# A change to a kernel

A Trainium2 kernel in raw Bass. Each change is traced through the code before it is run; then its result is given, and at the end why.

## The inputs

The reference program's inputs, by name, type and shape:

~~~text
L0_attn_x: float32 [16, 512, 128]
L0_attn_Wq: float32 [128, 128]
L0_attn_Wk: float32 [128, 128]
L0_attn_Wv: float32 [128, 128]
L0_attn_Wproj: float32 [128, 128]
L0_attn_lambda_q1: float32 [4]
L0_attn_lambda_k1: float32 [4]
L0_attn_lambda_q2: float32 [4]
L0_attn_lambda_k2: float32 [4]
L0_ffn_ln1_w: float32 [128]
L0_ffn_ln2_w: float32 [128]
L0_ffn_Wq: float32 [128, 128]
L0_ffn_Wk: float32 [128, 32]
L0_ffn_Wv: float32 [128, 32]
L0_ffn_Wo: float32 [128, 128]
L0_ffn_Wr: float32 [128, 8]
L0_ffn_Wg: float32 [8, 128, 256]
L0_ffn_Wu: float32 [8, 128, 256]
L0_ffn_Wd: float32 [8, 256, 128]
L1_attn_Wq: float32 [8, 128, 128]
L1_attn_bq: float32 [8, 128]
L1_attn_Wk: float32 [8, 128, 128]
L1_attn_bk: float32 [8, 128]
L1_attn_Wv: float32 [8, 128, 128]
L1_attn_bv: float32 [8, 128]
L1_attn_Wo: float32 [8, 128, 128]
L1_attn_bo: float32 [8, 128]
L1_attn_ln1_s: float32 [8, 128]
L1_attn_ln1_b: float32 [8, 128]
L1_attn_W1: float32 [8, 128, 512]
L1_attn_b1: float32 [8, 512]
L1_attn_W2: float32 [8, 512, 128]
L1_attn_b2: float32 [8, 128]
L1_attn_ln2_s: float32 [8, 128]
L1_attn_ln2_b: float32 [8, 128]
L1_ffn_fast_b: float32 [16, 16]
L1_ffn_w_fc: float32 [512, 128]
L1_ffn_w_proj: float32 [128, 512]
L1_ffn_u: float32 [512, 16]
L1_ffn_v: float32 [16, 128]
L1_ffn_gate: float32 []
~~~

## The kernel

This version passes the check below. Parts that the changes do not touch are left out, as marked.

~~~python
from contextlib import ExitStack
import concourse.bass as bass
from concourse import mybir
F32 = mybir.dt.float32
BF16 = mybir.dt.bfloat16
F32R = mybir.dt.float32r
ALU = mybir.AluOpType
ACT = mybir.ActivationFunctionType
AX = mybir.AxisListType
P = 128
SEQ = 512
NT = SEQ // P
# ... lines 13 to 18 left out
LN_EPS = 1e-5
OFF_DIAG = {0: (512, 384), 2: (896, 128), 1: (1024, 256)}
HEAD_COLS = 1280
E = 8
REGION = 16 * SEQ + SEQ
TILES = 39
SPARE = 7
# ... lines 26 to 37 stand in the diff
    RING = 5
    BUF = 3
# ... lines 40 to 47 left out
    with ExitStack() as ctx:
        def sb(name, shape, dt=F32):
            return ctx.enter_context(nc.sbuf_tensor("ga_" + name, shape, dt))
        def sem(name):
            own.append(nc.alloc_semaphore(name="ga_" + name))
            return own[-1]
# ... lines 54 to 59 left out
        xn = sb("xn", [P, NT, P])
# ... lines 61 to 77 left out
        mT = sb("mT", [48, SEQ], BF16)
        oT = sb("oT", [P, SEQ])
# ... lines 80 to 115 stand in the diff
        S = ctx.enter_context(nc.psum_tensor("ga_S", [P, 6, 512], F32))
        O = ctx.enter_context(nc.psum_tensor("ga_O", [P, 512], F32))
        M = ctx.enter_context(nc.psum_tensor("ga_M", [P, 512], F32))
# ... lines 119 to 126 left out
        xT_filled = sem("xT_filled")
# ... lines 128 to 165 left out
        clipped = sem("clipped")
        squared = sem("squared")
        row_ready = sem("row_ready")
        h_turned = sem("h_turned")
        h_copied = sem("h_copied")
        logits_filled = sem("logits_filled")
        logits_taken = sem("logits_taken")
        sel_ready = sem("sel_ready")
        ranks_filled = sem("ranks_filled")
        ranks_taken = sem("ranks_taken")
        slots_ready = sem("slots_ready")
        scattered = [sem("scattered0"), sem("scattered1")]
# ... lines 178 to 185 stand in the diff
            return 0 <= c < NB
        def score_banks(u):
# ... lines 188 to 192 left out
        def pe_program(pe):
# ... lines 194 to 265 left out
            def turn_h(r):
                bank_free()
                pe.wait_ge(row_ready, r + 1)
                for t in range(NT):
                    last = pe.transpose(M[:, t * P:(t + 1) * P], rows[:, r % 2, t, 0:P],
                                        C["ident"][:, :])
                last.then_inc(h_turned, 1)
                taken[0] = (h_copied, r + 1)
            def route(r):
                bank_free()
                for t in range(NT):
                    last = pe.matmul(M[:, t * E:(t + 1) * E], hT[:, t * P:(t + 1) * P], wr[:, :],
                                     start=(t == 0), stop=(t == NT - 1), skip_group_check=True)
                last.then_inc(logits_filled, 1)
                taken[0] = (logits_taken, r + 1)
            def rank(r):
                bank_free()
                pe.wait_ge(sel_ready, r + 1)
                pe.matmul(M[:, 0:NT * E], matsb[:, 0, :], sel[:, :, :], start=True, stop=False,
                          skip_group_check=True)
                for t in range(1, NT):
                    pe.matmul(M[:, t * E:NT * E], matsb[:, 1, :], sel[:, 0:NT - t, :], start=False,
                              stop=False, skip_group_check=True)
                for t in range(NT):
                    last = pe.matmul(M[:, NT * E:NT * E + E], matsb[:, 1, :], sel[:, t, :],
                                     start=False, stop=(t == NT - 1), skip_group_check=True)
                last.then_inc(ranks_filled, 1)
                taken[0] = (ranks_taken, r + 1)
# ... lines 294 to 372 left out
            project_q(1)
# ... lines 374 to 380 stand in the diff
                    m = 8 * b + s + 1 + AHEAD
# ... lines 382 to 439 left out
        def act_program(act):
# ... lines 441 to 473 left out
            def squares(p):
                act.wait_ge(clipped, p + 1)
                if p:
                    act.wait_ge(row_ready, p)
                for t in range(NT):
                    last = act.activation(junk[:, t, :], tile_of(H, p, t), ACT.Square,
                                          accum_out=ss[:, t:t + 1])
                last.then_inc(squared, 1)
            def copy_h(r):
                act.wait_ge(h_turned, r + 1)
                if r:
                    act.wait_ge(logits_filled, r)
                act.activation(hT[:, :], M[:, :], ACT.Copy).then_inc(h_copied, 1)
# ... lines 487 to 509 left out
            def ratios(r):
                act.wait_ge(gap_ready, r + 1)
                if r >= 2:
                    act.wait_ge(scattered[r % 2], 16 * 2 * NT * (r // 2))
# ... lines 514 to 520 stand in the diff
                    attending = 0 <= n < 8 * NB
# ... lines 522 to 545 left out
                    if s == 5 and exists(c3):
# ... lines 547 to 553 stand in the diff
                pool.wait_ge(stats_ready, c)
                pool.tensor_tensor(rstd[:, 0, :], mv[:, :, 1], C["ln_eps"][:, :], ALU.add)
                pool.drain()
                pool.tensor_tensor(rstd[:, 0, :], rstd[:, 0, :], C["half"][:, 0:NT], ALU.pow)
# ... lines 558 to 564 left out
                pool.tensor_tensor(rstd[:, 1, :], rstd[:, 1, :], C["half"][:, 0:NT], ALU.pow)
# ... lines 566 to 596 left out
            def clip(p):
                pool.wait_ge(sum_done, p + 1)
                h = H[:, 4 * p:4 * p + 4, :]
                pool.tensor_scalar(h, h, 100.0, -100.0, ALU.min, ALU.max).then_inc(clipped, 1)
            def make_rows(p):
                pool.wait_ge(squared, p + 1)
                pool.tensor_scalar(ss[:, :], ss[:, :], 1.0 / P, LN_EPS, ALU.mult, ALU.add)
                pool.drain()
                pool.tensor_tensor(ss[:, :], ss[:, :], C["half"][:, 0:NT], ALU.pow)
                pool.drain()
                if p >= 2:
                    pool.wait_ge(h_turned, p - 1)
                    pool.wait_ge(scattered[p % 2], 16 * 2 * NT * (p // 2))
                pool.tensor_scalar(rows[:, p % 2, :, P], token[:, :], float(SEQ * p), None, ALU.add)
                pool.tensor_tensor(rows[:, p % 2, :, 0:P], H[:, 4 * p:4 * p + 4, :],
                                   ss[:, :].unsqueeze(2).to_broadcast([P, NT, P]), ALU.mult
                                   ).then_inc(row_ready, 1)
            def weigh_rows(r):
                pool.wait_ge(ratio_ready, r + 1)
                pool.tensor_scalar(weight[:, :], ratio[:, r % 2, :], 1.0, None, ALU.add)
                pool.drain()
                pool.wait_ge(row_ready, r + 1)
                pool.tensor_tensor(rows[:, r % 2, :, P + 1], weight[:, :], minus_one[:, :], ALU.pow
                                   ).then_inc(weighted, 1)
            def scatter(r, j, tiles):
                done = 16 * 2 * NT * (r // 2)
                if j == 0:
# ... lines 624 to 631 stand in the diff
                                       float(NTOK), None, ALU.add)
                    pool.tensor_tensor(rows[:, r % 2, :, P + 1], rows[:, r % 2, :, P + 1],
                                       ratio[:, r % 2, :], ALU.mult)
                    pool.drain()
# ... lines 636 to 642 stand in the diff
            pool.memset(blank[:, 0:P], 0.0)
            pool.memset(blank[:, P:P + 1], 2.0 * NTOK)
            pool.memset(blank[:, P + 1:ROW], 0.0)
            pool.memset(minus_one[:, :], -1.0)
            pool.drain()
# ... lines 648 to 654 stand in the diff
                        rotate(c2)
# ... lines 656 to 658 left out
                    if s == 3 and 2 <= c3 < NB:
                        scales(c3)
# ... lines 661 to 676 stand in the diff
                    v.wait_ge(h_ready, c)
                for t in range(NT):
                    v.bn_stats(stats[:, t, :], tile_of(XT, c, t))
# ... lines 680 to 770 left out
            def choose(r):
# ... lines 772 to 792 left out
                v.tensor_tensor(sel[:, :, :], one[:, 0, :, :], one[:, 1, :, :], ALU.add
                                ).then_inc(sel_ready, 1)
            def place(r):
                v.wait_ge(ranks_filled, r + 1)
                v.tensor_tensor(pos[:, :, :], M[:, 0:NT * E].rearrange("p (t e) -> p t e", t=NT),
                                run[:, :].unsqueeze(1).to_broadcast([P, NT, E]), ALU.add)
                v.drain()
                v.tensor_tensor(run[:, :], run[:, :], M[:, NT * E:NT * E + E], ALU.add
                                ).then_inc(ranks_taken, 1)
                for j in range(2):
                    v.tensor_tensor(one[:, j, :, :], one[:, j, :, :], pos[:, :, :], ALU.mult)
                v.drain()
                v.tensor_reduce(slotf[:, :, :], one[:, :, :, :], AX.X, ALU.add)
                v.drain()
# ... lines 807 to 848 stand in the diff
                v.tensor_tensor(plan[:, 0, :], tile_no, plan[:, 0, :], ALU.subtract)
                v.drain()
                v.tensor_scalar(plan[:, 0, :], plan[:, 0, :], float(SEQ), None, ALU.mult)
                v.drain()
# ... lines 853 to 861 stand in the diff
            measure(1)
# ... lines 863 to 873 left out
            v.tensor_copy(run[:, :], first_row)
# ... lines 875 to 881 stand in the diff
                    scanning = 0 <= m < 8 * NB and b > -2
# ... lines 883 to 910 left out
                    if s == 1 and exists(r):
                        choose(r)
                    if s == 2 and 2 <= c3 < NB:
# ... lines 914 to 920 stand in the diff
                if c >= 3:
                    sp.wait_ge(q_loaded, 32 * (c - 2))
                sp.dma_start(stq[c % 2, :, 0:3, :], partsQ[:, 0:1, :].to_broadcast([P, 3, SEQ])
# ... lines 924 to 969 left out
            for k in range(SPARE):
                sp.dma_start(rows_of(xs, E * REGION + SEQ * k),
                             blank[:, :].unsqueeze(1).to_broadcast([P, NT, ROW])).then_inc(padded, 16)
            for b in range(-1, NB):
# ... lines 974 to 978 left out
                    load_k(c2)
# ... lines 980 to 992 stand in the diff
            block.scalar(act_program)
# ... lines 994 to 997 left out
def diff_attention(nc, C, XT, G, NB):
# ... lines 999 to 1007 left out
    with ExitStack() as ctx:
        def sb(name, shape, dt=F32):
            return ctx.enter_context(nc.sbuf_tensor("da_" + name, shape, dt))
        def sem(name):
            own.append(nc.alloc_semaphore(name="da_" + name))
            return own[-1]
# ... lines 1014 to 1022 left out
        xn = sb("xn", [P, NT, P])
# ... lines 1024 to 1061 left out
        xT_filled = sem("xT_filled")
# ... lines 1063 to 1108 left out
        Q, K = 0, 1
# ... lines 1110 to 1480 left out
                pool.tensor_tensor(rstd[:, :], rstd[:, :], C["half"][:, 0:NT], ALU.pow
                                   ).then_inc(rstd_ready, 1)
# ... lines 1483 to 1500 left out
                pool.tensor_tensor(rstd0, rstd0, C["half"][:, 0:NT], ALU.pow)
# ... lines 1502 to 1508 left out
                pool.tensor_tensor(both, both, C["half"][:, 0:NT], ALU.pow)
# ... lines 1510 to 1850 left out
def pairs_of_batches(eng, NB, step):
# ... lines 1852 to 1856 left out
    step(NB - 2, 0, False, False)
# ... lines 1858 to 1864 stand in the diff
    YR = 4
# ... lines 1866 to 1871 stand in the diff
            return ctx.enter_context(nc.sbuf_tensor("moe_" + name, shape, dt))
        def ps(name, shape, dt=F32):
            return ctx.enter_context(nc.psum_tensor("moe_" + name, shape, dt))
        def sem(name):
            own.append(nc.alloc_semaphore(name="moe_" + name))
            return own[-1]
# ... lines 1878 to 1886 left out
        weight = sb("weight", [P, YR, NT])
# ... lines 1888 to 1890 left out
        D = ps("D", [P, 2, 512])
        M = ps("M", [P, 512])
        T = ps("T", [P, 512])
# ... lines 1894 to 1918 left out
        wprT_filled = sem("wprT_filled")
# ... lines 1920 to 1925 stand in the diff
            def turn(j):
                pe.wait_ge(x_loaded[j % XR], 16 * (j // XR + 1))
# ... lines 1928 to 1950 left out
            def down(j):
# ... lines 1952 to 1954 left out
                for t in range(NT):
                    for f in range(FC):
                        last = pe.matmul(D[:, j % 2, t * P:(t + 1) * P],
                                         aT[:, j % 2, f, t * P:(t + 1) * P],
                                         w[:, j % XR, 2, f * P:(f + 1) * P],
# ... lines 1960 to 1967 stand in the diff
                if k == 3:
                    pe.wait_ge(fv_copied, 1)
                    for t in range(KC):
                        last = pe.matmul(T[:, t * P:(t + 1) * P], W["uT"][:, t * P:(t + 1) * P],
                                         W["fv"][:, :], start=(t == 0), stop=(t == KC - 1),
                                         skip_group_check=True)
# ... lines 1974 to 1988 left out
            for j in range(TILES):
                gate_up(j, 0)
                gate_up(j, 1)
                if j + 1 < TILES:
# ... lines 1993 to 1998 stand in the diff
            def silu(j, f):
# ... lines 2000 to 2009 left out
            def copy_w(j):
                act.wait_ge(w_loaded[j % XR], 16 * (j // XR + 1))
# ... lines 2012 to 2021 left out
            def ternary(k):
                if k == 2:
                    act.wait_ge(fv_filled, 1)
                    act.activation(W["fv"][:, :], T[0:16, 0:P], ACT.Copy).then_inc(fv_copied, 1)
                if k == 15:
                    act.wait_ge(wprT_filled, 1)
                    act.activation(W["wprT"][:, :, :], T[:, :].rearrange("p (k n) -> p k n", k=KC),
                                   ACT.Copy).then_inc(wprT_ready, 1)
                if k == 17:
# ... lines 2031 to 2036 stand in the diff
            for j in range(TILES):
                if j + 1 < TILES:
# ... lines 2039 to 2041 left out
                if j + 1 < TILES:
# ... lines 2043 to 2048 stand in the diff
                v.wait_ge(silu_ready, FC * j + f + 1)
# ... lines 2050 to 2060 left out
            def address(j):
                v.wait_ge(x_loaded[j % XR], 16 * (j // XR + 1))
# ... lines 2063 to 2081 left out
            def ternary(k):
# ... lines 2083 to 2139 left out
                if k == 18:
                    v.wait_ge(wfcT_high_ready, 1)
# ... lines 2142 to 2147 stand in the diff
            for j in range(TILES):
                if j + 1 < TILES:
# ... lines 2150 to 2155 left out
                if j:
# ... lines 2157 to 2165 stand in the diff
                for t in range(NT):
                    pool.indirect_dma_start(
# ... lines 2168 to 2173 stand in the diff
            def load_x(j):
                row = sp.value_load(R["plan"][0:1, 0, j:j + 1], min_val=0, max_val=LAST_ROW)
                sp.dma_start(x[:, j % XR, :, :], rows_of(R["xs"], row)).then_inc(x_loaded[j % XR], 16)
            def load_w(j):
                e = sp.value_load(R["plan"][0:1, 1, j:j + 1], min_val=0, max_val=E - 1)
                sp.dma_start(w[:, j % XR, :, :],
                             C["experts_dram"][ds(e, 1), :, :, :].rearrange("a p k f -> p (a k) f")
                             ).then_inc(w_loaded[j % XR], 16)
# ... lines 2182 to 2188 left out
            def store_parts(k):
                sp.wait_ge(low_ready, k + 1)
                sp.dma_start(R["split"][k], parts[:, k % 2, :, :, :].bitcast(F32)).then_inc(parts_stored[k % 2], 16)
# ... lines 2192 to 2194 left out
                    sp.dma_start(lnw[:, :], C["ln2w_dram"]).then_inc(lnw_loaded, 16)
                load_w(j)
# ... lines 2197 to 2209 stand in the diff
                        load_raw(block_at(j) + 2)
            for k in range(2):
                sp.wait_ge(parts_stored[k], 16 * ((NBLK + 1 - k) // 2))
# ... lines 2213 to 2220 left out
def collect(nc, C, XT, H, XC, R, NB):
    GR = 4
    own = []
    with ExitStack() as ctx:
        def sb(name, shape, dt=F32):
            return ctx.enter_context(nc.sbuf_tensor("tc_" + name, shape, dt))
        def sem(name):
            own.append(nc.alloc_semaphore(name="tc_" + name))
            return own[-1]
# ... lines 2230 to 2235 left out
        xn = sb("xn", [P, 2, NT, P])
        A = ctx.enter_context(nc.psum_tensor("tc_A", [P, 3, 512], F32))
# ... lines 2238 to 2240 left out
        clipped = sem("clipped")
# ... lines 2242 to 2296 left out
                pool.tensor_tensor(rstd[:, b % 2, :], rstd[:, b % 2, :], C["half"][:, 0:NT], ALU.pow)
# ... lines 2298 to 2342 left out
def ternary_weights(nc, ctx):
    def sb(name, shape, dt=F32):
        return ctx.enter_context(nc.sbuf_tensor("ff_" + name, shape, dt))
    W = {"wfc": sb("wfc", [P, 4, P]), "wpr": sb("wpr", [P, 512]), "uT": sb("uT", [16, 512]),
         "fbT": sb("fbT", [16, 16]), "vv": sb("vv", [16, P]), "gate": sb("gate", [P, 1]),
         "fv": sb("fv", [16, P]), "scl": sb("scl", [P, 5]), "rcp": sb("rcp", [P, 5]),
         "tfc": sb("tfc", [P, 4, P]), "tpr": sb("tpr", [P, 512]),
         "wfcT": sb("wfcT", [P, 2, 4, P], F32R), "wprT": sb("wprT", [P, 4, P]),
         "xT": sb("xT", [P, 2, 2, SEQ], F32R)}
# ... lines 2352 to 2359 left out
def ternary_stage(nc, C, XT, XC, W, NB):
# ... lines 2361 to 2364 left out
    with ExitStack() as ctx:
        def sb(name, shape, dt=F32):
            return ctx.enter_context(nc.sbuf_tensor("ff_" + name, shape, dt))
        def ps(name, shape, dt=F32):
            return ctx.enter_context(nc.psum_tensor("ff_" + name, shape, dt))
        def sem(name):
            return C["sems"].enter_context(nc.semaphore("ff_" + name))
# ... lines 2372 to 2375 left out
        xn = sb("xn", [P, 2, NT, P])
# ... lines 2377 to 2389 left out
        xT_filled = sem("xT_filled")
# ... lines 2391 to 2472 left out
                pool.tensor_tensor(rstd[:, c % 2, :], rstd[:, c % 2, :], C["half"][:, 0:NT],
                                   ALU.pow).then_inc(rstd_ready, 1)
# ... lines 2475 to 2555 left out
        def sb(name, shape, dt=F32):
            return ctx.enter_context(nc.sbuf_tensor("lb_" + name, shape, dt))
        def ps(name, shape, dt=F32):
            return ctx.enter_context(nc.psum_tensor("lb_" + name, shape, dt))
        def sem(name):
            return C["sems"].enter_context(nc.semaphore("lb_" + name))
# ... lines 2562 to 2581 left out
        xs = sb("xs", [P, 2, 2, SEQ], F32R)
# ... lines 2583 to 2598 left out
        K = ps("K", [P, 512])
        V = ps("V", [P, 512])
        H = ps("H", [P, 2, 512])
# ... lines 2602 to 2896 left out
                pool.tensor_tensor(out[:, :], out[:, :], C["half"][:, 0:NT], ALU.pow
                                   ).then_inc(done, 1)
# ... lines 2899 to 2946 left out
                pool.tensor_tensor(back_rstd[:, c, :], back_rstd[:, c, :], C["half"][:, 0:NT], ALU.pow
                                   ).then_inc(back_rstd_ready, 1)
# ... lines 2949 to 3089 left out
def layer_stack_kernel(nc, C):
    NB, NBLK = C["x_dram"].shape[0], C["bqkv_dram"].shape[0]
    NTILES = NB * NT
    with ExitStack() as sems, ExitStack() as ctx:
        def sb(name, shape, dt=F32):
            return ctx.enter_context(nc.sbuf_tensor(name, shape, dt))
        C = dict(C, sems=sems)
        XT = sb("XT", [P, NTILES, P])
        ident = sb("ident", [P, P])
        identb = sb("identb", [P, P], BF16)
        half = sb("half", [P, NT])
        G = {"wq": sb("g_wq", [P, 2, P]), "wk": sb("g_wk", [P, 64]), "wv": sb("g_wv", [P, 32]),
             "lnw": sb("g_lnw", [P, 1]), "rope": sb("g_rope", [P, 2, SEQ]),
             "k_rope": sb("g_k_rope", [64, SEQ]), "pair_sum": sb("g_pair_sum", [64, 32]),
             "ones": sb("g_ones", [3, SEQ], BF16), "q0": sb("g_q0", [P, 8, SEQ], BF16),
             "k0": sb("g_k0", [P, 4, SEQ], BF16), "v0": sb("g_v0", [P, NT, 4, 32]),
             "mv0": sb("g_mv0", [P, NT, 2]), "rstd0": sb("g_rstd0", [P, 2, NT]),
             "stq": nc.dram_tensor("ga_stq", (2, P, 6, SEQ), BF16, kind="Internal").ap(),
             "stk": nc.dram_tensor("ga_stk", (2, 32, 6, SEQ), BF16, kind="Internal").ap()}
        rms_eps = sb("rms_eps", [P, 1])
        ln_eps = sb("ln_eps", [P, NT])
        iota8 = sb("iota8", [P, 8])
        R = {"slot": sb("slot", [P, 2, 2, NT], mybir.dt.uint32),
             "plan": sb("plan", [P, 2, TILES], mybir.dt.int32),
             "pads": sb("pads", [P, E], mybir.dt.int32),
             "xs": nc.dram_tensor("moe_xs", (E * REGION + SPARE * SEQ, ROW), F32, kind="Internal").ap(),
             "ys": nc.dram_tensor("moe_ys", (2 * NTOK, P), F32, kind="Internal").ap(),
             "split": nc.dram_tensor("lb_split", (NBLK, P, 2, 7, P), F32, kind="Internal").ap()}
        C = dict(C, ident=ident, identb=identb, half=half, ln_eps=ln_eps, rms_eps=rms_eps, iota8=iota8)
        with ExitStack() as actx:
            half_masks = actx.enter_context(nc.sbuf_tensor("half_masks", [P, 2, 2, P], BF16))
# ... lines 3121 to 3129 stand in the diff
            ternary_stage(nc, C, XT, XC, W, NB)
def kernel(**inputs):
# ... lines 3132 to 3135 left out
    B, T, D = i["L0_attn_x"].shape
# ... lines 3137 to 3157 left out
        "iota8": np.tile(np.arange(8, dtype=f), (P, 1)),
# ... lines 3159 to 3195 left out
    C, feed = {"lambda_init": 0.8 - 0.6 * float(np.exp(-0.3))}, {}
# ... lines 3197 to 3205 left out
~~~

## The check

Each version is built for the chip and then run in the instruction-level simulator with its race detector on. The run must end, and the outputs must be finite and agree with the reference within bounds. A version can fail by a data race, a semaphore race, a deadlock, NaN or inf, wrong values, a read of memory that it has not written, or a refusal by the build. The simulator fills memory that was never written with NaN and refuses most reads of bytes that still belong to an earlier tile.

## Change 1, to the kernel above

~~~diff
--- before.py
+++ after.py
@@ -26,12 +26,13 @@
 LAST_ROW = E * REGION + (SPARE - 1) * SEQ
 ROUTE_VECS = 24 + TILES + E * E + 4
 ROW = P + 2
+WHOLE = 20
 NTOK = 16 * SEQ
 def ds(start, size):
     return bass.ds(start, size)
 def tile_of(T, b, t):
     return T[:, ds(NT * b + t, 1), :].rearrange("p a d -> p (a d)")
-def grouped_attention(nc, C, XT, H, G, R, NB):
+def grouped_attention(nc, C, XT, H, G, T, R, NB):
     VD = 8
     KV = 4
     KR = 6 * HD
@@ -80,36 +81,15 @@
         rsum = sb("rsum", [P, 4 * NT])
         y = sb("y", [P, NT, P])
         yT = sb("yT", [P, SEQ])
-        wr = sb("wr", [P, E])
         ln2w = sb("ln2w", [P, 1])
         mats = sb("mats", [P, 2, P])
-        matsb = sb("matsb", [P, 2, P], BF16)
-        vecs = sb("vecs", [P, ROUTE_VECS])
-        blank = sb("blank", [P, ROW])
-        token = sb("token", [P, NT])
-        ss = sb("ss", [P, NT])
-        junk = sb("junk", [P, NT, P])
-        rows = sb("rows", [P, 2, NT, ROW])
-        hT = sb("hT", [P, SEQ])
-        logit = sb("logit", [P, NT, E])
-        top = sb("top", [P, NT, 8])
-        topi = sb("topi", [P, NT, 8], mybir.dt.uint32)
-        topf = sb("topf", [P, 2, NT])
-        one = sb("one", [P, 2, NT, E])
-        sel = sb("sel", [P, NT, E], BF16)
-        run = sb("run", [P, E])
-        pos = sb("pos", [P, NT, E])
-        slotf = sb("slotf", [P, 2, NT])
-        gap = sb("gap", [P, 2, NT])
-        ratio = sb("ratio", [P, 2, NT])
-        weight = sb("weight", [P, NT])
-        minus_one = sb("minus_one", [P, NT])
-        count = sb("count", [P, 3, E])
-        flat = xn[:, :, :].rearrange("p t d -> p (t d)")
-        over = flat[:, 0:TILES * E].rearrange("p (k e) -> p k e", e=E)
-        plan = flat[:, TILES * E:TILES * E + 2 * TILES].rearrange("p (i k) -> p i k", i=2)
+        (wr, matsb, vecs, token, blank, ss, junk, rows, hT, logit, top, topi,
+         topf, one, sel, run, pos, slotf, gap, ratio, weight, minus_one, count) = (T[n] for n in (
+            "wr", "matsb", "vecs", "token", "blank", "ss", "junk", "rows", "hT", "logit",
+            "top", "topi", "topf", "one", "sel", "run", "pos", "slotf", "gap", "ratio", "weight", "minus_one", "count"))
+        over = T["over"]
         first_row, steps, tile_no, upto = (
-            vecs[:, 0:8], vecs[:, 8:24], vecs[:, 24:24 + TILES], vecs[:, 24 + TILES:88 + TILES])
+            vecs[:, 0:8], vecs[:, 8:24], vecs[:, 24:24 + WHOLE], vecs[:, 24 + TILES:88 + TILES])
         xs = R["xs"]
         stq, stk = G["stq"], G["stk"]
         stm = nc.dram_tensor("ga_stm", (2, 48, SEQ), BF16, kind="Internal").ap()
@@ -178,8 +158,6 @@
         gap_ready = sem("gap_ready")
         ratio_ready = sem("ratio_ready")
         weighted = sem("weighted")
-        pads_ready = sem("pads_ready")
-        second_rows = sem("second_rows")
         plan_ready = sem("plan_ready")
         padded = sem("padded")
         def exists(c):
@@ -374,7 +352,7 @@
             scan(3)
             project_qs(1)
             project_kk(1)
-            for b in range(-1, NB + 2):
+            for b in range(-1, NB + 1):
                 p, c, c2, c3, r = b - 1, b + 1, b + 2, b + 3, b - 2
                 for s in range(8):
                     n = 8 * b + s + 1
@@ -514,7 +492,7 @@
                 act.activation(ratio[:, r % 2, :], gap[:, r % 2, :], ACT.Exp).then_inc(ratio_ready, 1)
             act.preload_act_table_set("natural_log_exp_and_others")
             copy_xT(1)
-            for b in range(-1, NB + 2):
+            for b in range(-1, NB + 1):
                 p, c, c2, c3, r = b - 1, b + 1, b + 2, b + 3, b - 2
                 for s in range(8):
                     n = 8 * b + s + 1
@@ -547,7 +525,7 @@
                         copy_xT(c3)
                     if attending:
                         exponentials(n, 2)
-                    if s == 6 and exists(p):
+                    if s == 6 and 0 <= p < NB - 1:
                         squares(p)
         def pool_program(pool):
             def scales(c):
@@ -624,8 +602,6 @@
                     pool.wait_ge(weighted, r + 1)
                 if j == 0:
                     pool.wait_ge(slots_ready, r + 1)
-                elif r == NB - 1:
-                    pool.wait_ge(second_rows, 1)
                 elif tiles[0] == 0:
                     pool.wait_ge(scattered[r % 2], done + 16 * NT)
                     pool.tensor_scalar(rows[:, r % 2, :, P], rows[:, r % 2, :, P],
@@ -636,7 +612,7 @@
                 for t in tiles:
                     pool.indirect_dma_start(
                         xs[:, :], bass.IndirectOffsetOnAxis(ap=R["slot"][:, r % 2, j, t:t + 1], axis=0),
-                        rows[:, (r + j) % 2 if r == NB - 1 else r % 2, t, :], None
+                        rows[:, r % 2, t, :], None
                         ).then_inc(scattered[r % 2], 16)
             scales(1)
             pool.memset(v12[:, :, :, :, :], 0.0)
@@ -648,7 +624,7 @@
             pool.memset(v12[:, :, :, :, VD:VD + 1], 1.0).then_inc(zeroed, 1)
             first_residual()
             residual(1)
-            for b in range(-1, NB + 2):
+            for b in range(-1, NB + 1):
                 p, c2, c3, r = b - 1, b + 2, b + 3, b - 2
                 for s in range(8):
                     if s == 0 and exists(c2):
@@ -661,16 +637,16 @@
                         normalise(c3)
                     if s == 5 and 1 <= c3 < NB:
                         residual(c3)
-                    if s == 5 and exists(p):
+                    if s == 5 and 0 <= p < NB - 1:
                         clip(p)
-                    if s == (5 if p == NB - 1 else 6) and exists(p):
+                    if s == 6 and 0 <= p < NB - 1:
                         make_rows(p)
                     if s == 4 and exists(r):
                         weigh_rows(r)
-                    if s >= 4 and exists(r):
+                    if s >= 4 and 0 <= r < NB - 2:
                         scatter(r, s // 6, ((0, 1), (2, 3))[s % 2])
             for half in range(2):
-                pool.wait_ge(scattered[half], 16 * 2 * NT * (NB // 2))
+                pool.wait_ge(scattered[half], 16 * 2 * NT * (NB // 2 - 1))
         def dve_program(v):
             def measure(c):
                 if c > 1:
@@ -807,42 +783,38 @@
                 if r >= 2:
                     v.wait_ge(scattered[r % 2], 16 * 2 * NT * (r // 2))
                 v.tensor_copy(R["slot"][:, r % 2, :, :], slotf[:, :, :]).then_inc(slots_ready, 1)
-            def make_plan():
-                n, tiles, below = (count[:, k, :] for k in range(3))
-                last = (NB - 1) % 2
-                v.wait_ge(xT_filled, NB - 1)
-                v.drain()
-                v.tensor_copy(R["pads"][:, :], run[:, :]).then_inc(pads_ready, 1)
-                v.wait_ge(row_ready, NB)
-                v.wait_ge(h_turned, NB - 1)
-                v.wait_ge(scattered[1 - last], 16 * 2 * NT * (NB // 2))
-                v.tensor_scalar(rows[:, 1 - last, :, P], rows[:, last, :, P], float(NTOK), None, ALU.add)
-                v.tensor_copy(rows[:, 1 - last, :, 0:P], rows[:, last, :, 0:P])
-                v.wait_ge(weighted, NB)
-                v.tensor_tensor(rows[:, 1 - last, :, P + 1], rows[:, last, :, P + 1], ratio[:, last, :],
-                                ALU.mult)
-                v.drain()
-                v.sem_inc(second_rows, 1)
+            n, whole, below = (count[:, k, :] for k in range(3))
+            used, plan = T["used"], T["plan"]
+            def count_whole():
+                v.memset(used[:, E:E + 1], 0.0)
                 v.tensor_tensor(n, run[:, :], first_row, ALU.subtract)
+                v.drain()
+                v.tensor_scalar(n, n, float(-SEQ), None, ALU.add)
                 v.drain()
                 v.tensor_tensor(over[:, 0:16, :].rearrange("p k e -> p e k"),
                                 n.unsqueeze(2).to_broadcast([P, E, 16]),
-                                steps.unsqueeze(1).to_broadcast([P, E, 16]), ALU.is_gt)
-                v.drain()
-                v.tensor_reduce(tiles, over[:, 0:16, :].rearrange("p k e -> p e k"), AX.X, ALU.add)
-                v.drain()
-                v.tensor_tensor(over[:, 0:E, :], tiles.unsqueeze(1).to_broadcast([P, E, E]),
+                                steps.unsqueeze(1).to_broadcast([P, E, 16]), ALU.is_ge)
+                v.drain()
+                v.tensor_reduce(whole, over[:, 0:16, :].rearrange("p k e -> p e k"), AX.X, ALU.add)
+                v.drain()
+                v.tensor_tensor(over[:, 0:E, :], whole.unsqueeze(1).to_broadcast([P, E, E]),
                                 upto.rearrange("p (a e) -> p a e", a=E), ALU.mult)
                 v.drain()
                 v.tensor_reduce(below, over[:, 0:E, :], AX.X, ALU.add)
                 v.drain()
-                v.tensor_tensor(over[:, :, :], below.unsqueeze(1).to_broadcast([P, TILES, E]),
-                                tile_no.unsqueeze(2).to_broadcast([P, TILES, E]), ALU.is_le)
+                v.tensor_tensor(used[:, 0:E], whole, below, ALU.subtract)
+                v.drain()
+                v.tensor_scalar(used[:, 0:E], used[:, 0:E], float(WHOLE), 0.0, ALU.add, ALU.max)
+                v.drain()
+                v.tensor_tensor(used[:, 0:E], used[:, 0:E], whole, ALU.min)
+            def plan_whole():
+                v.tensor_tensor(over[:, :, :], below.unsqueeze(1).to_broadcast([P, WHOLE, E]),
+                                tile_no.unsqueeze(2).to_broadcast([P, WHOLE, E]), ALU.is_le)
                 v.drain()
                 v.tensor_reduce(plan[:, 1, :], over[:, :, :], AX.X, ALU.add)
                 v.drain()
                 v.tensor_tensor(over[:, :, :], over[:, :, :],
-                                tiles.unsqueeze(1).to_broadcast([P, TILES, E]), ALU.mult)
+                                whole.unsqueeze(1).to_broadcast([P, WHOLE, E]), ALU.mult)
                 v.drain()
                 v.tensor_reduce(plan[:, 0, :], over[:, :, :], AX.X, ALU.add)
                 v.drain()
@@ -853,9 +825,7 @@
                 v.scalar_tensor_tensor(out=plan[:, 0, :], in0=plan[:, 1, :], scalar=float(REGION),
                                        in1=plan[:, 0, :], op0=ALU.mult, op1=ALU.add)
                 v.drain()
-                v.tensor_scalar(plan[:, 1, :], plan[:, 1, :], float(E - 1), None, ALU.min)
-                v.drain()
-                v.tensor_copy(R["plan"][:, :, :], plan[:, :, :]).then_inc(plan_ready, 1)
+                v.tensor_copy(R["plan"][:, :, 0:WHOLE], plan[:, :, :]).then_inc(plan_ready, 1)
             def scan(m):
                 for part in range(3):
                     take_max(m, part)
@@ -875,7 +845,7 @@
             v.tensor_copy(token[:, :], vecs[:, 88 + TILES:92 + TILES])
             v.tensor_scalar(wr[:, :], wr[:, :], ln2w[:, 0:1], None, ALU.mult)
             v.tensor_copy(matsb[:, :, :], mats[:, :, :])
-            for b in range(-1, NB + 2):
+            for b in range(-1, NB + 1):
                 p, c, c2, c3, r = b - 1, b + 1, b + 2, b + 3, b - 2
                 for s in range(8):
                     m = 8 * b + s + 1 + AHEAD
@@ -914,7 +884,10 @@
                         measure(c3)
                     if s == 3 and exists(c):
                         shift(c)
-            make_plan()
+                    if s == 7 and b == NB - 1:
+                        count_whole()
+                    if s == 0 and b == NB:
+                        plan_whole()
         def sp_program(sp):
             def store_q(c):
                 sp.wait_ge(q_split, c)
@@ -980,13 +953,8 @@
                 if exists(c):
                     store_max(c)
                     load_max(c)
-            sp.wait_ge(pads_ready, 1)
-            for e in range(E):
-                row = sp.value_load(R["pads"][0:1, e:e + 1], min_val=0, max_val=E * REGION)
-                sp.dma_start(rows_of(xs, row), blank[:, :].unsqueeze(1).to_broadcast([P, NT, ROW])
-                             ).then_inc(padded, 16)
             sp.wait_ge(plan_ready, 1)
-            sp.wait_ge(padded, 16 * (SPARE + E))
+            sp.wait_ge(padded, 16 * SPARE)
         with nc.Block() as block:
             block.sync(sp_program)
             block.tensor(pe_program)
@@ -1858,7 +1826,7 @@
     step(NB - 1, 1, False, True)
 def rows_of(D, row):
     return D[ds(row, SEQ), :].rearrange("(t p) d -> p t d", p=P)
-def expert_tiles(nc, C, R, W, NBLK):
+def expert_tiles(nc, C, H, K, R, W, NBLK, NB):
     F = 256
     FC = F // P
     XR = 4
@@ -1866,6 +1834,9 @@
     KC = 4
     MAGIC = 1.5 * 2.0 ** 23
     FIRST = 18
+    REST = TILES - WHOLE
+    LAST = NB - 1
+    HELD = (NB - 2) % 2
     own = []
     with ExitStack() as ctx:
         def sb(name, shape, dt=F32):
@@ -1920,6 +1891,26 @@
         wprT_ready = sem("wprT_ready")
         wfcT_filled = sem("wfcT_filled")
         wfcT_high_ready = sem("wfcT_high_ready")
+        clipped = sem("clipped")
+        squared = sem("squared")
+        row_ready = sem("row_ready")
+        h_turned = sem("h_turned")
+        h_copied = sem("h_copied")
+        logits_filled = sem("logits_filled")
+        logits_taken = sem("logits_taken")
+        gap_ready = sem("gap_ready")
+        ratio_ready = sem("ratio_ready")
+        sel_ready = sem("sel_ready")
+        ranks_filled = sem("ranks_filled")
+        ranks_taken = sem("ranks_taken")
+        slots_ready = sem("slots_ready")
+        scattered = [sem("scattered0"), sem("scattered1")]
+        pads_ready = sem("pads_ready")
+        padded = sem("padded")
+        plan_ready = sem("plan_ready")
+        h_last = H[:, NT * LAST:NT * LAST + NT, :]
+        new, held = LAST % 2, HELD
+        rows, ratio, gap, slot = K["rows"], K["ratio"], K["gap"], R["slot"]
         def block_at(j):
             return (j - 3) // 2 if j >= 3 and j % 2 and (j - 3) // 2 < NBLK else None
         def pe_program(pe):
@@ -1960,8 +1951,35 @@
                                          start=(t == 0 and f == 0), stop=(f == FC - 1),
                                          skip_group_check=True)
                 last.then_inc(down_filled, 1)
+            def turn_h():
+                pe.wait_ge(row_ready, 1)
+                for t in range(NT):
+                    last = pe.transpose(T[:, t * P:(t + 1) * P], rows[:, new, t, 0:P],
+                                        C["ident"][:, :])
+                last.then_inc(h_turned, 1)
+            def route():
+                pe.wait_ge(h_copied, 1)
+                for t in range(NT):
+                    last = pe.matmul(T[:, t * E:(t + 1) * E], K["hT"][:, t * P:(t + 1) * P],
+                                     K["wr"][:, :], start=(t == 0), stop=(t == NT - 1),
+                                     skip_group_check=True)
+                last.then_inc(logits_filled, 1)
+            def rank():
+                before, ones, sel = K["matsb"][:, 0, :], K["matsb"][:, 1, :], K["sel"]
+                pe.wait_ge(logits_taken, 1)
+                pe.wait_ge(sel_ready, 1)
+                pe.matmul(T[:, 0:NT * E], before, sel[:, :, :], start=True, stop=False,
+                          skip_group_check=True)
+                for t in range(1, NT):
+                    pe.matmul(T[:, t * E:NT * E], ones, sel[:, 0:NT - t, :], start=False,
+                              stop=False, skip_group_check=True)
+                for t in range(NT):
+                    last = pe.matmul(T[:, NT * E:NT * E + E], ones, sel[:, t, :], start=False,
+                                     stop=(t == NT - 1), skip_group_check=True)
+                last.then_inc(ranks_filled, 1)
             def ternary(k):
                 if k == 1:
+                    pe.wait_ge(ranks_taken, 1)
                     pe.wait_ge(tern_loaded, 16 * 6)
                     pe.matmul(T[0:16, 0:P], W["fbT"][:, :], W["vv"][:, :], start=True, stop=True
                               ).then_inc(fv_filled, 1)
@@ -1993,6 +2011,12 @@
                     turn(j + 1)
                 if j:
                     down(j - 1)
+                if j == 0:
+                    turn_h()
+                if j == 1:
+                    route()
+                if j == 2:
+                    rank()
                 ternary(j - FIRST)
             down(TILES - 1)
         def act_program(act):
@@ -2031,6 +2055,19 @@
                     act.wait_ge(wfcT_filled, 1)
                     act.activation(W["wfcT"][:, 0, :, :], T[:, :].rearrange("p (k n) -> p k n", k=KC),
                                    ACT.Copy).then_inc(wfcT_high_ready, 1)
+            def squares():
+                act.wait_ge(clipped, 1)
+                for t in range(NT):
+                    last = act.activation(K["junk"][:, t, :], h_last[:, t, :], ACT.Square,
+                                          accum_out=K["ss"][:, t:t + 1])
+                last.then_inc(squared, 1)
+            def copy_h():
+                act.wait_ge(h_turned, 1)
+                act.activation(K["hT"][:, :], T[:, :], ACT.Copy).then_inc(h_copied, 1)
+            def ratios():
+                act.wait_ge(gap_ready, 1)
+                act.activation(ratio[:, new, :], gap[:, new, :], ACT.Exp).then_inc(ratio_ready, 1)
+            squares()
             copy_w(0)
             act.wait_ge(lnw_loaded, 16)
             copy_x(0)
@@ -2043,6 +2080,10 @@
                     copy_x(j + 1)
                 if block_at(j) is not None:
                     high_part(block_at(j))
+                if j == 0:
+                    copy_h()
+                if j == 2:
+                    ratios()
                 ternary(j - FIRST)
         def dve_program(v):
             def gated(j, f):
@@ -2142,6 +2183,96 @@
                     v.tensor_tensor(W["wfcT"][:, 1, :, :],
                                     T[:, :].rearrange("p (k n) -> p k n", k=KC),
                                     W["wfcT"][:, 0, :, :].bitcast(F32), ALU.subtract)
+            def choose():
+                logit, top, topi, topf, one = (K[n] for n in ("logit", "top", "topi", "topf", "one"))
+                v.wait_ge(logits_filled, 1)
+                v.tensor_copy(logit[:, :, :], T[:, 0:NT * E].rearrange("p (t e) -> p t e", t=NT)
+                              ).then_inc(logits_taken, 1)
+                v.drain()
+                for t in range(NT):
+                    v.max(top[:, t, :], logit[:, t, :])
+                v.drain()
+                for t in range(NT):
+                    v.max_index(topi[:, t, :], top[:, t, :], logit[:, t, :])
+                v.tensor_tensor(gap[:, new, :], top[:, :, 1], top[:, :, 0], ALU.subtract
+                                ).then_inc(gap_ready, 1)
+                v.drain()
+                v.tensor_copy(topf[:, :, :].rearrange("p j t -> p t j"), topi[:, :, 0:2])
+                v.drain()
+                v.tensor_tensor(one[:, :, :, :].rearrange("p j t e -> p (j t) e"),
+                                C["iota8"][:, :].unsqueeze(1).to_broadcast([P, 2 * NT, E]),
+                                topf[:, :, :].rearrange("p j t -> p (j t)").unsqueeze(2
+                                ).to_broadcast([P, 2 * NT, E]), ALU.is_equal)
+                v.drain()
+                v.tensor_tensor(K["sel"][:, :, :], one[:, 0, :, :], one[:, 1, :, :], ALU.add
+                                ).then_inc(sel_ready, 1)
+            def place():
+                pos, run, one, slotf = (K[n] for n in ("pos", "run", "one", "slotf"))
+                v.wait_ge(ranks_filled, 1)
+                v.tensor_tensor(pos[:, :, :], T[:, 0:NT * E].rearrange("p (t e) -> p t e", t=NT),
+                                run[:, :].unsqueeze(1).to_broadcast([P, NT, E]), ALU.add)
+                v.drain()
+                v.tensor_tensor(run[:, :], run[:, :], T[:, NT * E:NT * E + E], ALU.add
+                                ).then_inc(ranks_taken, 1)
+                for j in range(2):
+                    v.tensor_tensor(one[:, j, :, :], one[:, j, :, :], pos[:, :, :], ALU.mult)
+                v.drain()
+                v.tensor_reduce(slotf[:, :, :], one[:, :, :, :], AX.X, ALU.add)
+                v.drain()
+                v.tensor_copy(slot[:, new, :, :], slotf[:, :, :]).then_inc(slots_ready, 1)
+                v.tensor_copy(R["pads"][:, :], run[:, :]).then_inc(pads_ready, 1)
+            def plan_rest(k):
+                vecs, used, over, plan = (K[n] for n in ("vecs", "used", "over", "plan"))
+                n, tiles, below = (K["count"][:, i, :] for i in range(3))
+                first_row, steps, tile_no, upto = (
+                    vecs[:, 0:8], vecs[:, 8:24], vecs[:, 24:24 + REST], vecs[:, 24 + TILES:88 + TILES])
+                if k == 0:
+                    v.tensor_tensor(n, K["run"][:, :], first_row, ALU.subtract)
+                    v.drain()
+                    v.tensor_tensor(over[:, 0:16, :].rearrange("p k e -> p e k"),
+                                    n.unsqueeze(2).to_broadcast([P, E, 16]),
+                                    steps.unsqueeze(1).to_broadcast([P, E, 16]), ALU.is_gt)
+                if k == 1:
+                    v.drain()
+                    v.tensor_reduce(tiles, over[:, 0:16, :].rearrange("p k e -> p e k"), AX.X, ALU.add)
+                    v.drain()
+                    v.tensor_tensor(n, tiles, used[:, 0:E], ALU.subtract)
+                if k == 2:
+                    v.drain()
+                    v.tensor_tensor(tiles, used[:, 1:E + 1], tiles, ALU.subtract)
+                    v.tensor_tensor(over[:, 0:E, :], n.unsqueeze(1).to_broadcast([P, E, E]),
+                                    upto.rearrange("p (a e) -> p a e", a=E), ALU.mult)
+                if k == 3:
+                    v.drain()
+                    v.tensor_reduce(below, over[:, 0:E, :], AX.X, ALU.add)
+                    v.drain()
+                    v.tensor_tensor(over[:, 0:REST, :], below.unsqueeze(1).to_broadcast([P, REST, E]),
+                                    tile_no.unsqueeze(2).to_broadcast([P, REST, E]), ALU.is_le)
+                if k == 4:
+                    v.drain()
+                    v.tensor_reduce(plan[:, 1, 0:REST], over[:, 0:REST, :], AX.X, ALU.add)
+                    v.drain()
+                    v.tensor_tensor(over[:, 0:REST, :], over[:, 0:REST, :],
+                                    tiles.unsqueeze(1).to_broadcast([P, REST, E]), ALU.mult)
+                if k == 5:
+                    v.drain()
+                    v.tensor_reduce(plan[:, 0, 0:REST], over[:, 0:REST, :], AX.X, ALU.add)
+                    v.drain()
+                    v.tensor_tensor(plan[:, 0, 0:REST], tile_no, plan[:, 0, 0:REST], ALU.add)
+                if k == 6:
+                    v.drain()
+                    v.tensor_scalar(plan[:, 0, 0:REST], plan[:, 0, 0:REST], used[:, 0:1], float(SEQ),
+                                    ALU.add, ALU.mult)
+                    v.drain()
+                    v.scalar_tensor_tensor(out=plan[:, 0, 0:REST], in0=plan[:, 1, 0:REST],
+                                           scalar=float(REGION), in1=plan[:, 0, 0:REST],
+                                           op0=ALU.mult, op1=ALU.add)
+                if k == 7:
+                    v.drain()
+                    v.tensor_scalar(plan[:, 1, 0:REST], plan[:, 1, 0:REST], float(E - 1), None, ALU.min)
+                    v.drain()
+                    v.tensor_copy(R["plan"][:, :, WHOLE:TILES], plan[:, :, 0:REST]
+                                  ).then_inc(plan_ready, 1)
             rest_of_w(0)
             v.wait_ge(lnw_loaded, 16)
             rest_of_x(0)
@@ -2157,9 +2288,51 @@
                     take(j - 1)
                 if block_at(j) is not None:
                     low_part(block_at(j))
+                if j == 1:
+                    choose()
+                if j == 2:
+                    place()
+                plan_rest(j - 4)
                 ternary(j - FIRST)
             take(TILES - 1)
         def pool_program(pool):
+            def clip():
+                pool.tensor_scalar(h_last, h_last, 100.0, -100.0, ALU.min, ALU.max
+                                   ).then_inc(clipped, 1)
+            def make_rows():
+                ss = K["ss"]
+                pool.wait_ge(squared, 1)
+                pool.tensor_scalar(ss[:, :], ss[:, :], 1.0 / P, LN_EPS, ALU.mult, ALU.add)
+                pool.drain()
+                pool.tensor_tensor(ss[:, :], ss[:, :], C["half"][:, 0:NT], ALU.pow)
+                pool.drain()
+                pool.tensor_scalar(rows[:, new, :, P], K["token"][:, :], float(SEQ * LAST), None, ALU.add)
+                pool.tensor_tensor(rows[:, new, :, 0:P], h_last,
+                                   ss[:, :].unsqueeze(2).to_broadcast([P, NT, P]), ALU.mult
+                                   ).then_inc(row_ready, 1)
+            def weigh_rows():
+                weight = K["weight"]
+                pool.wait_ge(ratio_ready, 1)
+                pool.tensor_scalar(weight[:, :], ratio[:, new, :], 1.0, None, ALU.add)
+                pool.drain()
+                pool.tensor_tensor(rows[:, new, :, P + 1], weight[:, :], K["minus_one"][:, :], ALU.pow)
+                pool.drain()
+            def second_choice(i):
+                pool.wait_ge(scattered[i], 16 * NT)
+                pool.tensor_scalar(rows[:, i, :, P], rows[:, i, :, P], float(NTOK), None, ALU.add)
+                pool.tensor_tensor(rows[:, i, :, P + 1], rows[:, i, :, P + 1], ratio[:, i, :], ALU.mult)
+                pool.drain()
+            def scatter(i, choice):
+                for t in range(NT):
+                    pool.indirect_dma_start(
+                        R["xs"][:, :],
+                        bass.IndirectOffsetOnAxis(ap=slot[:, i, choice, t:t + 1], axis=0),
+                        rows[:, i, t, :], None).then_inc(scattered[i], 16)
+            clip()
+            scatter(held, 0)
+            make_rows()
+            second_choice(held)
+            scatter(held, 1)
             for j in range(TILES):
                 pool.wait_ge(dest_ready, j + 1)
                 pool.wait_ge(y_ready, j + 1)
@@ -2168,6 +2341,13 @@
                         R["ys"][:, :], bass.IndirectOffsetOnAxis(ap=dest[:, j % YR, t:t + 1], axis=0),
                         y[:, j % YR, t * P:(t + 1) * P], None, bounds_check=2 * NTOK - 1, oob_is_err=False
                         ).then_inc(y_stored[j % YR], 16)
+                if j == 2:
+                    weigh_rows()
+                    pool.wait_ge(slots_ready, 1)
+                    scatter(new, 0)
+                if j == 4:
+                    second_choice(new)
+                    scatter(new, 1)
             for k in range(YR):
                 pool.wait_ge(y_stored[k], 16 * NT * ((TILES + YR - 1 - k) // YR))
         def sp_program(sp):
@@ -2197,13 +2377,26 @@
             load_raw(0)
             load_raw(1)
             load_ternary_weights(sp, C, W, tern_loaded)
+            def pad(e):
+                if e == 0:
+                    sp.wait_ge(pads_ready, 1)
+                row = sp.value_load(R["pads"][0:1, e:e + 1], min_val=0, max_val=E * REGION)
+                sp.dma_start(rows_of(R["xs"], row),
+                             K["blank"][:, :].unsqueeze(1).to_broadcast([P, NT, ROW])).then_inc(padded, 16)
             for j in range(TILES):
+                if j + XR == WHOLE:
+                    sp.wait_ge(plan_ready, 1)
+                    sp.wait_ge(padded, 16 * E)
+                    for half in range(2):
+                        sp.wait_ge(scattered[half], 16 * 2 * NT)
                 if j + XR < TILES:
                     sp.wait_ge(x_turned, j + 1)
                     sp.wait_ge(dest_ready, j + 1)
                     load_x(j + XR)
                     sp.wait_ge(y_ready, j + 1)
                     load_w(j + XR)
+                if 0 <= j - 6 < E:
+                    pad(j - 6)
                 if block_at(j) is not None:
                     store_parts(block_at(j))
                     if block_at(j) + 2 < NBLK:
@@ -3121,9 +3314,24 @@
             A = dict(C, half_masks=half_masks)
             diff_attention(nc, A, XT, G, NB)
             H = actx.enter_context(nc.sbuf_tensor("H", [P, NTILES, P], F32))
-            grouped_attention(nc, A, XT, H, G, R, NB)
+            def held(name, shape, dt=F32):
+                return actx.enter_context(nc.sbuf_tensor(name, shape, dt))
+            T = {"wr": held("g_wr", [P, E]), "matsb": held("g_matsb", [P, 2, P], BF16),
+                 "vecs": held("g_vecs", [P, ROUTE_VECS]), "token": held("g_token", [P, NT]),
+                 "blank": held("g_blank", [P, ROW]), "ss": held("g_ss", [P, NT]),
+                 "junk": held("g_junk", [P, NT, P]), "rows": held("g_rows", [P, 2, NT, ROW]),
+                 "hT": held("g_hT", [P, SEQ]), "logit": held("g_logit", [P, NT, E]),
+                 "top": held("g_top", [P, NT, 8]), "topi": held("g_topi", [P, NT, 8], mybir.dt.uint32),
+                 "topf": held("g_topf", [P, 2, NT]), "one": held("g_one", [P, 2, NT, E]),
+                 "sel": held("g_sel", [P, NT, E], BF16), "run": held("g_run", [P, E]),
+                 "pos": held("g_pos", [P, NT, E]), "slotf": held("g_slotf", [P, 2, NT]),
+                 "gap": held("g_gap", [P, 2, NT]), "ratio": held("g_ratio", [P, 2, NT]),
+                 "weight": held("g_weight", [P, NT]), "minus_one": held("g_minus_one", [P, NT]),
+                 "count": held("g_count", [P, 3, E]), "used": held("g_used", [P, E + 1]),
+                 "over": held("g_over", [P, WHOLE, E]), "plan": held("g_plan", [P, 2, WHOLE])}
+            grouped_attention(nc, A, XT, H, G, T, R, NB)
             W = ternary_weights(nc, actx)
-            expert_tiles(nc, C, R, W, NBLK)
+            expert_tiles(nc, C, H, T, R, W, NBLK, NB)
             XC = H[:, :, :].rearrange("p (b t) d -> p b (t d)", t=NT)
             collect(nc, C, XT, H, XC, R, NB)
             linear_blocks(nc, C, R, XT, XC, W["xT"], NBLK, NB)
~~~

### Trace

1. The hunks in order.
- `WHOLE = 20`; `grouped_attention` gains `T`.
- 23 routing tensors come from `T`; `over`, `plan` stop aliasing `xn`; `tile_no` is 20 wide.
- `pads_ready`, `second_rows` leave; all engine loops end at `b = NB`.
- Squares, clip and `make_rows` stop at batch NB-2; scatter stops at NB-3; the final Pool wait falls to `NB // 2 - 1`.
- `make_plan` becomes `count_whole` and `plan_whole`, writing `R["plan"]` columns 0:20.
- SP drops the pads.
- `expert_tiles` gains semaphores, PE routing in bank `T`, ACT squares/copy/exp, DVE choose/place/`plan_rest`, Pool row making and scatters, and SP pads plus a gate at `j + XR == WHOLE`.
- The top level allocates the tensors in `actx`.

2. Tuple unpack. Left: 12 names, then 11, so 23. Right: 10 on one line, 13 on the next, also 23, in the same order. `T` also holds `used`, `over`, `plan`, each read by name.

3. Loop bounds, with NB = 16. At the last trip, b = 16, r = 14 and p = 15. So choose, place, `ratios` and `weigh_rows` still run for batch 14. `make_rows(14)` runs at b = 15, making `row_ready` 15, which is what `weigh_rows(14)` waits for. Scatters run for r = 0..13, seven per half, and the final wait is 16*2*4*7 = 896 per half: exact. `ratios(14)` waits `scattered[0]` for 128*7, met by r = 0,2,..,12. The removed block held waits on `xT_filled`, `row_ready`, `h_turned`, `scattered[1 - last]` and `weighted`; each protected a row copy or an `xn` alias that is gone.

4. Does `count_whole` count rows not yet in DRAM? It runs at b = 15, s = 7, when r = 13. `place(14)` cannot precede b = 16. Only batches 0..13 enter `run`, and all are scattered before the block ends. The exact s of `place` is in left-out lines; it must come early enough for `scatter` at s = 4 and 5 to be useful.

5. Are there always 20 whole tiles? 14 batches give 14336 rows, 28 tiles' worth. Eight remainders of at most 511 sum to at most 4088, and being a multiple of 512 to at most 3584. So at least 21 whole tiles exist. Dropping the clamp to `E - 1` is safe. `n - SEQ >= 512k` counts floor(n/512), and `used = clip(20 - prefix, 0, whole)` takes exactly the first 20.

6. `plan_rest` arithmetic. The tile within expert e should be `used[e] + k - sum of (tiles - used)` over earlier experts. Rewriting gives `used[0] + k + sum(used[e'+1] - tiles[e'])`, which is the code after k = 2 replaces `tiles`. For expert 8, `used[E]` is 0, set by `v.memset(used[:, E:E + 1], 0.0)`, so surplus tiles land at `8*REGION + 512*i`. Total tiles lie in 32..39, so i is at most 6, and SPARE is 7. Every dependent pair has a `v.drain()` between, including across the k steps. REST = 19 fits the 20-wide buffers.

7. Bank `T`. `turn_h` at PE j = 0, ACT `copy_h`, `route` behind `h_copied`, DVE copy behind `logits_filled`, `rank` behind `logits_taken` and `sel_ready`, `place` behind `ranks_filled`. The next printed use is ternary k = 1 at j = 19, and it has `pe.wait_ge(ranks_taken, 1)`. `ranks_taken` rides the second read; the first is drained before it. The start=True matmuls clear bits only when no older group is open. Whether the left-out lines of `turn` use `T` cannot be read.

8. Cycles? Pool runs `clip`, four DMAs, then waits `squared`; ACT calls `squares()` first, needing only `clipped`. PE j = 0 needs `row_ready` from Pool. ACT `copy_h` follows. DVE j = 1 takes tile 0 and then waits `logits_filled`; PE `route` stands after `down(0)`, whose input is made earlier on DVE. DVE j = 2 waits for `rank` after `down(1)`, likewise earlier. Pool at j = 2 waits `ratio_ready` (ACT j = 2) and `slots_ready` (DVE j = 2), while `y` has four slots. No circle among printed lines.

9. `rows` and its DMAs. The held half is 14 % 2 = 0, the new one 1. `scatter(held, 0)` reads half 0 while `make_rows` writes half 1: disjoint. `second_choice` waits 16*NT = 64, with only four DMAs issued by then. The Trainium skill's page on DMA bandwidth and descriptors says only the full count means landed; 64 is the full count of all four, so rewriting columns P and P+1 is safe. The new half waits 64 likewise at j = 4, and `pool.drain()` precedes each scatter of computed columns.

10. SP gate. At j = 16 it waits `plan_ready` 1, `padded` 128 and both `scattered` 128. Pads go out at j = 6..13, eight of 16. Each half issues 8 DMAs, 128. `plan_ready` comes at DVE j = 11, independent of SP j = 16. `load_x(20)` therefore follows every late write; `load_x(19)`, at j = 15, reads column 19, written before this block.

11. Is there a DRAM race between early loads and late scatters? Tiles 0..19 are full with batches 0..13. Batches 14 and 15 land at ranks beyond those rows, and pads begin at the final `run`. The rows are disjoint. The row values of the pads and the new half's slot offsets are complete: `pads_ready` and `slots_ready` cover them.

12. H. `clip` works on `H[:, 60:64, :]`, written in the earlier block; ACT reads it after `clipped`; `make_rows` follows on Pool. `collect` comes later.

13. Does `n`, now a name of `dve_program`, collide with the DVE loop? Printed loop lines set `p, c, c2, c3, r`, `m` and `scanning`. An assignment to `n` in lines 883 to 910 would break `count_whole`; those are left out.

14. Space. The moved tensors come to about 12 KiB per partition and now stay alive through the later stages; the total cannot be formed. PSUM is unchanged, and Pool touches no PSUM. `pos` and `run` each take one PSUM input.

15. Forecast: no fault follows from the printed lines. The riskiest new access is `load_x` of a partly filled tile beside the late scatters; `sp.wait_ge(scattered[half], 16 * 2 * NT)` with `padded` closes it. What remains is SBUF space in later stages and the left-out loop bodies. The expectation is a pass.

Verdict before the run: it passes the check (chance of passing: 77 in 100).

### Result

The version passed the check. It also gave the right result on a Trainium2 chip.

## Why change 1 passed

A near version failed with a data race:

~~~text
RaceCondition: Single-core race (core 0)
READ(g_count) without proper synchronization with prior op WRITE(g_count) which is DVE instruction #1953, but this READ is only synchronized with DVE instructions through #1952.
Prior Instruction I-26244 : DVE TensorTensor out=[dt.float32@g_count_set:[[24, 128], [1, 8]]] in=[dt.float32@g_count_set+8:[[24, 128], [1, 8]], dt.float32@g_used_set:[[9, 128], [1, 8]]] op=AluOpType.subtract 
Current Instruction I-26263 : DVE TensorTensor out=[dt.float32@g_over_set:[[160, 128], [1, 64]]] in=[dt.float32@g_count_set:[[24, 128], [0, 8], [1, 8]], dt.float32@g_vecs_set+63:[[131, 128], [1, 64]]] op=AluOpType.mult 
~~~

From that version to this one (the hunks that bear on the fault; 2 others are left out):

~~~diff
--- before.py
+++ after.py
@@ -2239,4 +2239,5 @@
                     v.tensor_tensor(n, tiles, used[:, 0:E], ALU.subtract)
                 if k == 2:
+                    v.drain()
                     v.tensor_tensor(tiles, used[:, 1:E + 1], tiles, ALU.subtract)
                     v.tensor_tensor(over[:, 0:E, :], n.unsqueeze(1).to_broadcast([P, E, E]),
~~~

The near version broke in the chain in `plan_rest`, which is cut into steps k = 0 to 7, one per tile trip. Step k = 1 ends with `v.tensor_tensor(n, tiles, used[:, 0:E], ALU.subtract)`. Step k = 2 reads `n` in the multiply by `upto`. The `v.drain()` that now opens k = 2 orders the two.

The near version lacked that drain. Its message names this pair: I-26244 subtracts `g_used_set` from `g_count_set+8` into `g_count_set`. I-26263 multiplies `g_count_set` by `g_vecs_set+63`, which is 24 + 39, the start of `upto`. The read was synchronized only through DVE instruction #1952, and the write is #1953.

The deciding rule comes from the message: DVE program order alone does not cover a read of an earlier DVE result. The Trainium skill's VectorE page agrees that the automatic flush after each op does not make a same-engine read-after-write safe. It also measured that one intervening DVE op removed the stale read. In the near version the `tiles` subtraction stands between the pair, so chip harm there is doubtful; that version on a chip: not run.

The late work is closed by SP at j = 16: `plan_ready` 1, `padded` 128 and both `scattered` 128 come before `load_x(20)`.

The trace in hindsight. One clause of step 1 is too wide: it says that all engine loops end at `b = NB`, while SP's printed loop, `for b in range(-1, NB):`, ends at NB-1. Nothing later rests on it. Step 6 decided the case: "Every dependent pair has a `v.drain()` between, including across the k steps" covers the pair that the near version raced on. Step 15 named another access as riskiest, `load_x` beside the late scatters, and the counts of step 10 close it.

Recounted: 896 per half in step 3; 28 tiles' worth and at least 21 whole ones in step 5; 32 to 39 tiles in step 6; 11,832 bytes for step 14's "about 12 KiB".

Steps 4, 7 and 13 rested on left-out lines, and step 14 could form no total. The build shows that space suffices. The pass shows that the place of `place`, any use of bank `T` by `turn` and the name `n` did no harm in the checked run.

To carry over. When a chain of dependent DVE instructions is split into steps spread over loop trips, check that an explicit drain or wait stands between each step's last write and the next step's read of it, because program order alone did not satisfy the race detector here.
